# Two-layer sequence model with attention, MLPs and per-role adapters

A Trainium2 kernel in raw Bass, and a series of changes to it. Each change is traced through the code, then its result is given.

The kernel first multiplies pairs of weight matrices into fused matrices, then runs two layers over two halves of the batch: attention, two MLPs streamed in weight groups, and an adapter with normalisation over eight row tiles. For its main matmuls, each fp32 operand is split into a HI part by ACT and a LO part by DVE, and PE sums the three products listed in `PRODUCTS`. SP loads weight lots into the single staging buffer `raw` and tile parameters into `rolep`, and GpSimd prepares constants and zero fills. Every engine runs its own instruction stream, and explicit semaphores with running counts order the reuse of SBUF buffers and PSUM banks between engines.

## The inputs

The reference program's inputs, by name, type and shape:

~~~text
x: float32 [32, 64, 512]
itok_B_17_1546: int32 [32]
itok_B_1_2: int32 [32]
_lenS: int32 [32]
L0_cond_Wq: float32 [512, 512]
L0_cond_Wk: float32 [512, 512]
L0_cond_Wv: float32 [512, 512]
L0_cond_Wp: float32 [512, 512]
L0_cond_bp: float32 [512]
L0_cond_cW1: float32 [512, 2048]
L0_cond_cb1: float32 [2048]
L0_cond_cW2: float32 [2048, 512]
L0_cond_cb2: float32 [512]
L0_cond_mW1: float32 [1024, 2048]
L0_cond_mb1: float32 [2048]
L0_cond_mW2: float32 [2048, 512]
L0_cond_mb2: float32 [512]
L1_cond_W_down: float32 [3, 512, 256]
L1_cond_b_down: float32 [3, 256]
L1_cond_W_up: float32 [3, 256, 512]
L1_cond_b_up: float32 [3, 512]
L1_cond_gamma: float32 [3, 512]
L1_cond_beta: float32 [3, 512]
L2_cond_Wq: float32 [512, 512]
L2_cond_Wk: float32 [512, 512]
L2_cond_Wv: float32 [512, 512]
L2_cond_Wp: float32 [512, 512]
L2_cond_bp: float32 [512]
L2_cond_cW1: float32 [512, 2048]
L2_cond_cb1: float32 [2048]
L2_cond_cW2: float32 [2048, 512]
L2_cond_cb2: float32 [512]
L2_cond_mW1: float32 [1024, 2048]
L2_cond_mb1: float32 [2048]
L2_cond_mW2: float32 [2048, 512]
L2_cond_mb2: float32 [512]
L3_cond_W_down: float32 [3, 512, 256]
L3_cond_b_down: float32 [3, 256]
L3_cond_W_up: float32 [3, 256, 512]
L3_cond_b_up: float32 [3, 512]
L3_cond_ln_w: float32 [3, 512]
L3_cond_ln_b: float32 [3, 512]
~~~

## The kernel

This version passes the check below. Parts that the changes do not touch are left out, as marked.

~~~python
from contextlib import ExitStack
import concourse.bass as bass
from concourse import mybir
F32 = mybir.dt.float32
F32R = mybir.dt.float32r
I32 = mybir.dt.int32
ALU = mybir.AluOpType
ACT = mybir.ActivationFunctionType
AX_X = mybir.AxisListType.X
P = 128
V = 512
KC = V // P
HID = 4 * V
BN = 256
ROLES = 3
BATCHES, SEQ = 32, 64
HALVES = 2
LAYERS = 2
T = BATCHES * SEQ // HALVES
NB = BATCHES // HALVES
TB = 512
NTB = T // TB
TILES = T // P
TPB = TB // P
GH = 256
MC = GH // P
NG = HID // GH
STEPS = NG * NTB
UP_C, UP_M = KC * GH, 2 * KC * GH
DN = MC * V
LOT = UP_M + DN
JOBS = 2 * NG + 4
RP = BN + 3 * V
SCALE = float(V) ** -0.5
EPS = 1e-5
CB1, MB1 = 0, HID // P
BP, CB2, MB2 = 2 * (HID // P), 2 * (HID // P) + KC, 2 * (HID // P) + 2 * KC
NBIAS = 2 * (HID // P) + 3 * KC
HI, LO = 0, 1
PRODUCTS = ((HI, HI), (HI, LO), (LO, HI))
def cond_seq_kernel(nc, x_in, fuse_in, c_in, m_in, down_in, up_in, roles_in, bias_in, codes_in, role_in, out):
    with ExitStack() as ctx:
        def sb(name, shape, dt):
            return ctx.enter_context(nc.sbuf_tensor(name, shape, dt))
        def sem(name):
            return ctx.enter_context(nc.semaphore(name))
        fused = nc.dram_tensor("fused", (2 * LAYERS, P, KC * V), F32, kind="Internal").ap()
# ... lines 48 to 75 left out
        ps = [ctx.enter_context(nc.psum_tensor(f"ps{i}", [P, 512], F32)) for i in range(8)]
# ... lines 77 to 80 left out
        def tmp(s, a, n):
            return acc[:, s * 2048 + a:s * 2048 + a + n]
        xc = [tmp(s, 0, 512).rearrange("p (k t) -> p k t", k=KC) for s in range(2)]
        hp = [tmp(s, 1024, 256) for s in range(2)]
        hg = [tmp(s, 1280, 256) for s in range(2)]
        y = [tmp(s, 1536, 512) for s in range(2)]
        xz = [hs[:, s, :, :, :].rearrange("p l m (k b t) -> p l (m k) b t", k=2, b=4) for s in range(2)]
        t_bank = [[ps[i] for i in (2, 3, 4, 5)], [ps[i] for i in (6, 7, 0, 1)]]
        v_bank = [[ps[0], ps[1]], [ps[2], ps[3]]]
        s_bank, pt_bank = [ps[6], ps[4]], [ps[7], ps[5]]
        a_bank = [[ps[i] for i in (2, 3, 4, 5)], [ps[i] for i in (6, 7, 4, 5)]]
        d_bank, u_bank, h_bank = [ps[6], ps[7]], [ps[0], ps[1], ps[5]], ps[2]
        back_bank = [ps[3], ps[4]] * (TILES // 2 - 1) + [ps[6], ps[7]]
        consts_in = sem("consts_in")
        x_loaded = [sem(f"x_loaded{b}") for b in range(NTB)]
        chunk_loaded = [sem(f"chunk_loaded{k}") for k in range(KC)]
        fuse_loaded = [sem(f"fuse_loaded{n}") for n in range(2 * LAYERS)]
        fuse_hi, fuse_lo, fuse_mm = sem("fuse_hi"), sem("fuse_lo"), sem("fuse_mm")
        fuse_copied, fused_hi, fused_lo = sem("fuse_copied"), sem("fused_hi"), sem("fused_lo")
        fuse_stored = [sem(f"fuse_stored{s}") for s in range(KC)]
        made = sem("made")
        codes_ready, oh_ready = sem("codes_ready"), sem("oh_ready")
        raw_loaded, w_hi, w_lo = sem("raw_loaded"), sem("w_hi"), sem("w_lo")
        xs_hi, xs_lo = sem("xs_hi"), sem("xs_lo")
        t_done, t_hi, t_lo = sem("t_done"), sem("t_hi"), sem("t_lo")
        v_done, v_hi, v_lo = sem("v_done"), sem("v_hi"), sem("v_lo")
        s_done, mx_done, sm_ready, ex_done = sem("s_done"), sem("mx_done"), sem("sm_ready"), sem("ex_done")
        rs_done, ri_done, p_zeroed, p_ready = sem("rs_done"), sem("ri_done"), sem("p_zeroed"), sem("p_ready")
        pt_done, pt_hi, pt_lo = sem("pt_done"), sem("pt_hi"), sem("pt_lo")
        pv_done, a_hi, a_lo = sem("pv_done"), sem("a_hi"), sem("a_lo")
        acc_init = sem("acc_init")
        up_done, h_hi, h_lo, dn_done, acc_done = (sem(n) for n in ("up_done", "h_hi", "h_lo", "dn_done", "acc_done"))
# ... lines 113 to 122 left out
        def job_qk(p): return JOBS * p
        def job_vp(p): return JOBS * p + 1
        def job_c(p, g): return JOBS * p + 2 + g
        def job_m(p, g): return JOBS * p + 2 + NG + g
        def job_d(p): return JOBS * p + 2 + 2 * NG
        def job_u(p): return JOBS * p + 3 + 2 * NG
        rflat = rolep[:, :, :].rearrange("p a b -> p (a b)")
        fuse_raw = [(acc[:, 0:2048], acc[:, 2048:4096]), (rflat[:, 0:2048], raw[:, 0:2048])]
# ... lines 131 to 133 left out
        def fuse_n(n):
            return 2 * (KC + n)
        def hp_n(e): return e + 3
        def b_n(e): return e + 3
        def fused_w(w, part):
            return cT[:, part, w * 2048:(w + 1) * 2048].rearrange("p (k n) -> p k n", k=KC)
        block = ctx.enter_context(nc.Block())
        @block.sync
        def _(sp):
            for k in range(KC):
                for o in range(2):
                    sp.dma_start(fuse_raw[0][o][:, k * V:(k + 1) * V], fuse_in[0, o, :, k * V:(k + 1) * V]).then_inc(chunk_loaded[k], 16)
            for n in range(1, 2 * LAYERS):
                if n >= 2:
                    sp.wait_ge(fuse_lo, fuse_n(n - 2))
                for o in range(2):
                    sp.dma_start(fuse_raw[n % 2][o], fuse_in[n, o]).then_inc(fuse_loaded[n], 16)
                if n == 1:
                    sp.dma_start(bias[:, :, :], bias_in).then_inc(consts_in, 16)
                    sp.dma_start(codes_i[:, :], codes_in).then_inc(consts_in, 16)
                    sp.dma_start(roles[:, :], role_in).then_inc(consts_in, 16)
            for b in range(NTB):
                sp.dma_start(x[:, :, b * TB:(b + 1) * TB], x_in[0, b]).then_inc(x_loaded[b], 16)
            for q in range(KC * 2 * LAYERS):
                sp.wait_ge(fuse_copied, q + 1)
                sp.dma_start(fused[q // KC, :, (q % KC) * V:(q % KC + 1) * V], stage[q % KC]).then_inc(fuse_stored[q % KC], 16)
            for s in range(KC):
                sp.wait_ge(fuse_stored[s], 16 * 2 * LAYERS)
            sp.wait_ge(consts_in, 48)
            def load_job(job, src, n):
                if isinstance(job, int) and job == 2:
                    return
                sp.wait_ge(w_lo, job)
                sp.dma_start(raw[:, 0:n], src).then_inc(raw_loaded, 16)
            def load_role(layer, half, i, cols, loaded):
                sp.nop(nofuse=True)
                for b in range(2):
                    r = sp.value_load(roles[0:1, bass.ds(half * NB + 2 * i + b, 1)], min_val=0, max_val=ROLES - 1)
                    sp.dma_start(rolep[b * SEQ:(b + 1) * SEQ, i % 2, cols],
                                 roles_in[layer, bass.ds(r, 1), cols].to_broadcast([SEQ, cols.stop - cols.start])).then_inc(loaded[i % 2], 16)
            with sp.Fori(0, HALVES) as half:
                for layer in range(LAYERS):
                    p = 2 * half + layer
                    def load_bd(i):
                        sp.wait_ge(hp_done, hp_n(8 * p + i - 2))
                        load_role(layer, half, i, slice(0, BN), bd_loaded)
                    def load_gb(i):
                        sp.wait_ge(b_done, b_n(8 * p + i - 2))
                        load_role(layer, half, i, slice(BN, RP), gb_loaded)
                    def store(i):
                        if layer == 1:
                            sp.wait_ge(b_done, b_n(8 * p + i))
                            sp.dma_start(out[bass.ds(half * T + i * P, P), :], y[i % 2]).then_inc(stored[i % 2], 16)
                    def next_x(b):
                        if layer == 1:
                            sp.wait_ge(xc_done, 8 * p + TPB * (b + 1))
                            sp.nop(nofuse=True)
                            with sp.If(half < HALVES - 1):
                                sp.dma_start(x[:, :, b * TB:(b + 1) * TB], x_in[1, b]).then_inc(x_loaded[b], 16)
                    load_job(job_c(p, 0), c_in[layer, 0], UP_C + DN)
                    for i in range(2):
                        load_bd(i)
                        load_gb(i)
                    with sp.Fori(1, NG) as g:
                        load_job(job_c(p, g), c_in[layer, bass.ds(g, 1)].rearrange("o p n -> p (o n)"), UP_C + DN)
                    with sp.Fori(0, NG) as g:
                        load_job(job_m(p, g), m_in[layer, bass.ds(g, 1)].rearrange("o p n -> p (o n)"), LOT)
                    load_job(job_d(p), down_in[layer], LOT)
                    load_job(job_u(p), up_in[layer], LOT)
                    nxt = 2 * layer
                    load_job(job_qk(p + 1), fused[nxt], 2048)
                    for i in range(2, 5):
                        load_bd(i)
                    load_job(job_vp(p + 1), fused[nxt + 1], 2048)
                    next_x(0)
                    for i in range(TILES):
                        if i == 4:
                            next_x(1)
                        store(i)
                        if i < TILES - 2:
                            load_gb(i + 2)
                        if i < TILES - 5:
                            load_bd(i + 5)
            for s in range(2):
                sp.wait_ge(stored[s], 16 * HALVES * TILES // 2)
        @block.gpsimd
        def _(pool):
            nc.gpsimd.memset(ident[:, :], 0.0).then_inc(made, 1)
            nc.gpsimd.iota(feat[:, :], [[P, KC]], base=0, channel_multiplier=1,
                           allow_small_or_imprecise_dtypes=True).then_inc(made, 1)
            nc.gpsimd.memset(mhalf[:, :], -0.5).then_inc(made, 1)
            pool.wait_ge(made, 1)
            nc.gpsimd.affine_select(out=ident[:, :], in_=ident[:, :], compare_op=ALU.not_equal, fill=1.0,
                                    base=0, pattern=[[-1, P]], channel_multiplier=1).then_inc(made, 1)
            for s in range(2):
                for a, free in ((HI, hp_done), (LO, b_done)):
                    nc.gpsimd.memset(hz[:, s, a, :, 1, :].bitcast(F32), 0.0).then_inc(free, 1)
            with pool.Fori(0, HALVES) as half:
                for layer in range(LAYERS):
                    p = 2 * half + layer
                    pool.wait_ge(xs_lo, 2 * KC * p + 1)
                    pool.wait_ge(oh_ready, LAYERS * KC)
                    pool.nop(nofuse=True)
                    nc.gpsimd.memset(pblk, 0.0).then_inc(p_zeroed, 1)
# ... lines 238 to 261 left out
        def _(pe):
            pe.wait_ge(made, 4)
            def product(out, pairs, start=True, stop=True):
                n, total = 0, 3 * len(pairs)
                for lhs, rhs, wait in pairs:
                    if wait is not None:
                        pe.wait_ge(*wait)
                    for a, b in PRODUCTS:
                        mm = nc.tensor.matmul(out, lhs(a), rhs(b), start=(start and n == 0), stop=(stop and n == total - 1))
                        n += 1
                return mm
            for k in range(KC):
                pe.wait_ge(fuse_lo, 2 * (k + 1))
                u, w = fuse_parts[0]
                for c in range(KC):
                    mm = product(fuse_bank[0][c][:, :], [(lambda a: u[:, a, k * V + c * P:k * V + (c + 1) * P],
                                                          lambda a: w[:, a, k * V:(k + 1) * V], None)], k == 0, k == KC - 1)
                    if k == KC - 1:
                        mm.then_inc(fuse_mm, 1)
            for n in range(1, 2 * LAYERS):
                pe.wait_ge(fuse_lo, fuse_n(n))
# ... lines 283 to 290 left out
            def attention(p, half, layer, b):
                cols = slice(b * TB, (b + 1) * TB)
                if b == 0:
                    pe.wait_ge(w_lo, job_qk(p) + 1)
                for j in range(KC):
                    if b == 0 and j == 2:
                        pe.wait_ge(w_lo, job_vp(p) + 1)
                    if b == 0 and layer == 1 and j in (1, 2):
                        pe.wait_ge(x_back, 8 * half + 4 + j)
                    product(t_bank[b][j][:, :], [
                        (lambda a, k=k: fused_w(0, a)[:, k, j * P:(j + 1) * P], lambda c, k=k: aT[:, c, k, cols],
                         (xs_lo, 8 * p + KC * b + k + 1) if j == 0 else None) for k in range(KC)]).then_inc(t_done, 1)
                    if b == 0 and layer == 1 and j % 2:
                        turn_back(p - 1, half, TILES - 2 + j // 2)
                if b == 0:
                    pe.wait_ge(t_lo, 8 * p + 1)
                def values(i):
                    if b == 1 and i < 2:
                        pe.wait_ge(a_lo, 8 * p + i + 1)
                    if i >= 2:
                        pe.wait_ge(v_lo, 8 * p + TPB * b + i - 1)
                    product(v_bank[b][i % 2][:, :], [
                        (lambda a, k=k: aT[:, a, k, b * TB + i * P:b * TB + (i + 1) * P], lambda c, k=k: fused_w(1, c)[:, k, :], None)
                        for k in range(KC)]).then_inc(v_done, 1)
                def scores():
                    if b == 1:
                        pe.wait_ge(a_lo, 8 * p + 3)
                    elif layer == 1:
                        pe.wait_ge(x_back, 8 * half + TILES - 1)
                    for i in range(TPB):
                        mm = product(s_bank[b][:, i * P:(i + 1) * P], [
                            (lambda a, j=j: hs[:, j // 2, a, j % 2, i * P:(i + 1) * P],
                             lambda c, j=j: aT[:, c, j, b * TB + i * P:b * TB + (i + 1) * P],
                             (t_lo, 8 * p + KC * b + j + 1) if i == 0 else None) for j in range(KC)])
                    mm.then_inc(s_done, 1)
                values(0)
                scores()
# ... lines 328 to 334 left out
                for i in range(TPB):
                    mm = nc.tensor.transpose(pt_bank[b][:, i * P:(i + 1) * P], pblk[:, i, :], ident[:, :])
                mm.then_inc(pt_done, 1)
                values(3)
                pe.wait_ge(pt_lo, 2 * p + b + 1)
                for i in range(TPB):
                    pe.wait_ge(v_lo, 8 * p + TPB * b + i + 1)
                    for f in range(KC):
# ... lines 343 to 345 left out
                        if i == TPB - 1:
                            mm.then_inc(pv_done, 1)
            def up(p, r, kind, g_job, s, b):
                kin = KC * (1 + kind)
                if b == 0:
                    pe.wait_ge(w_lo, g_job + 1)
                for m in range(MC):
                    if not (kind == 0 and isinstance(r, int) and r == 0):
# ... lines 354 to 365 left out
            def down(p, r, kind, s, b):
                base = UP_M if kind else UP_C
                for o in range(KC):
                    if not (kind == 0 and isinstance(r, int) and r == 0):
                        pe.wait_ge(acc_done, 128 * p + 4 * (r - 1) + o + 1)
                    product(ps[2 + o][:, :], [
                        (lambda a, m=m: slot[s][:, a, base + m * V + o * P:base + m * V + (o + 1) * P],
                         lambda c, m=m: hs[:, b, c, m, :],
                         (h_lo, 64 * p + 2 * r + m + 1) if o == 0 else None) for m in range(MC)]).then_inc(dn_done, 1)
            def mlp(p, kind):
# ... lines 376 to 378 left out
                def four(g0, last):
                    for t in range(4):
                        r = first + 2 * g0 + t
                        if not (last and t == 3):
                            n = t + 1
                            up(p, r + 1, kind, job(p, g0 + n // 2), (n // 2) % 2, n % 2)
                        down(p, r, kind, (t // 2) % 2, t % 2)
                if kind == 0:
                    four(0, False)
                    with pe.Fori(1, NG // 2 - 1) as gp:
                        four(2 * gp, False)
                else:
                    with pe.Fori(0, NG // 2 - 1) as gp:
                        four(2 * gp, False)
                four(NG - 2, True)
            def tile_roles(half, i):
                pe.nop(nofuse=True)
                return [pe.value_load(roles[0:1, bass.ds(half * NB + 2 * i + b, 1)], min_val=0, max_val=ROLES - 1)
                        for b in range(2)]
            def front(p, half, i):
                e, s = 8 * p + i, i % 2
                r = tile_roles(half, i)
                if i == 0:
                    pe.wait_ge(w_lo, job_d(p) + 1)
                if i < 2:
                    pe.wait_ge(xz_zeroed, 2 * p + i + 1)
                else:
                    pe.wait_ge(hp_done, hp_n(e - 2))
                pe.wait_ge(xz_lo, e + 1)
                n = 0
                for b in range(2):
                    for k in range(KC):
                        for a, c in PRODUCTS:
                            mm = nc.tensor.matmul(d_bank[s][:, 0:BN], xz[s][:, a, k, b:b + 2, :],
                                                  slot[0][:, c, bass.ds(r[b] * (KC * BN) + k * BN, BN)],
                                                  start=(n == 0), stop=(n == 6 * KC - 1))
                            n += 1
                mm.then_inc(d_done, 1)
                if i >= 3:
                    pe.wait_ge(y_done, e - 2)
                for k in range(KC):
                    mm = nc.tensor.matmul(u_bank[i % 3][:, k * P:(k + 1) * P], xc[s][:, k, :], ident[:, :], start=(k == 0), stop=False)
                mm.then_inc(t1_done, 1)
            def turn_h(p, i):
                e, s = 8 * p + i, i % 2
                pe.wait_ge(hg_done, e + 1)
                if i == 0:
                    pe.wait_ge(acc_done, 128 * p + 128)
                else:
                    pe.wait_ge(hz_lo, e)
                for k in range(2):
                    mm = nc.tensor.transpose(h_bank[:, k * P:(k + 1) * P], hg[s][:, k * P:(k + 1) * P], ident[:, :])
                mm.then_inc(t2_done, 1)
            def adapter_up(p, half, i):
                e, s = 8 * p + i, i % 2
                r = tile_roles(half, i)
                if i == 0:
                    pe.wait_ge(w_lo, job_u(p) + 1)
                pe.wait_ge(hz_lo, e + 1)
                n = 0
                for b in range(2):
                    for k in range(2):
                        for a, c in PRODUCTS:
# ... lines 442 to 444 left out
                            n += 1
                mm.then_inc(u_done, 1)
            def turn_back(p, half, i):
                pe.wait_ge(b_done, b_n(8 * p + i))
                if 2 <= i < TILES - 2:
                    pe.wait_ge(x_back, 8 * half + i - 1)
                for k in range(KC):
                    mm = nc.tensor.transpose(back_bank[i][:, k * P:(k + 1) * P], y[i % 2][:, k * P:(k + 1) * P], ident[:, :])
                mm.then_inc(t3_done, 1)
            with pe.Fori(0, HALVES) as half:
                for layer in range(LAYERS):
# ... lines 456 to 474 left out
        def _(act):
            def split_hi(job, n, dst, *free):
                act.wait_ge(raw_loaded, 16 * (job - 1))
                for w in free:
                    act.wait_ge(*w)
                nc.scalar.activation(dst, raw[:, 0:n], ACT.Copy).then_inc(w_hi, 1)
            def operands(n):
                if n == 0:
                    for k in range(KC):
                        act.wait_ge(chunk_loaded[k], 32)
                        for o in range(2):
                            cols = slice(k * V, (k + 1) * V)
                            nc.scalar.activation(fuse_parts[0][o][:, HI, cols], fuse_raw[0][o][:, cols], ACT.Copy).then_inc(fuse_hi, 1)
                    return
                act.wait_ge(fuse_loaded[n], 32)
                if n >= 2:
                    act.wait_ge(fuse_mm, KC * (n - 1))
                for o in range(2):
                    nc.scalar.activation(fuse_parts[n % 2][o][:, HI, :], fuse_raw[n % 2][o], ACT.Copy).then_inc(fuse_hi, 1)
            def results(n):
                for c in range(KC):
                    q = KC * n + c
                    act.wait_ge(fuse_mm, q + 1)
                    if n >= 2:
                        nc.scalar.activation(cT[:, HI, 2048 * (n - 2) + c * V:2048 * (n - 2) + (c + 1) * V],
                                             fuse_bank[n % 2][c][:, :], ACT.Copy)
                    if n >= 1:
                        act.wait_ge(fuse_stored[c], 16 * n)
                    nc.scalar.activation(stage[c], fuse_bank[n % 2][c][:, :], ACT.Copy).then_inc(fuse_copied, 1)
            def split_block(p, half, layer, b, k):
                if layer == 0:
                    act.wait_ge(x_loaded[b], 16 * (half + 1))
                else:
                    act.wait_ge(x_back, 8 * half + TPB * (b + 1))
                cols = slice(b * TB, (b + 1) * TB)
                nc.scalar.activation(aT[:, HI, k, cols], x[:, k, cols], ACT.Copy).then_inc(xs_hi, 1)
# ... lines 511 to 516 left out
            for k in range(KC):
                split_block(0, 0, 0, 0, k)
            results(3)
            act.wait_ge(consts_in, 48)
            def back(half, i):
                act.wait_ge(t3_done, 8 * half + i + 1)
                nc.scalar.activation(x[:, :, i * P:(i + 1) * P], back_bank[i][:, :].rearrange("p (k t) -> p k t", k=KC),
                                     ACT.Copy).then_inc(x_back, 1)
            def attention(p, half, layer, b):
                cols = slice(b * TB, (b + 1) * TB)
                for j in range(KC):
                    act.wait_ge(t_done, 8 * p + KC * b + j + 1)
                    nc.scalar.activation(hs[:, j // 2, HI, j % 2, :], t_bank[b][j][:, :], ACT.Copy).then_inc(t_hi, 1)
                    if b == 0 and layer == 1 and j % 2:
                        back(half, TILES - 2 + j // 2)
                def values(i):
                    act.wait_ge(v_done, 8 * p + TPB * b + i + 1)
                    nc.scalar.activation(slot[1][:, HI, i * V:(i + 1) * V], v_bank[b][i % 2][:, :], ACT.Copy).then_inc(v_hi, 1)
                values(0)
                if b == 0:
                    for k in range(KC):
                        split_block(p, half, layer, 1, k)
                act.wait_ge(sm_ready, 4 * p + 2 * b + 2)
                nc.scalar.activation(ex, sm, ACT.Exp, scale=SCALE).then_inc(ex_done, 1)
                values(1)
                values(2)
                act.wait_ge(pt_done, 2 * p + b + 1)
                nc.scalar.activation(slot[1][:, HI, 2048:2560], pt_bank[b][:, :], ACT.Copy).then_inc(pt_hi, 1)
                values(3)
                for f in range(KC):
                    act.wait_ge(pv_done, 8 * p + KC * b + f + 1)
                    nc.scalar.activation(aT[:, HI, f, cols], a_bank[b][f][:, :], ACT.Identity,
                                         bias=bias[:, layer, BP + f:BP + f + 1]).then_inc(a_hi, 1)
                if b == 0:
                    split_hi(job_c(p, 0), UP_C + DN, slot[0][:, HI, 0:UP_C + DN])
            def hidden(p, layer, kind, r, g, b):
                for m in range(MC):
# ... lines 554 to 564 left out
            def mlp(p, layer, kind):
                n = LOT if kind else UP_C + DN
                job = job_m if kind else job_c
                first = STEPS * kind
                def group(g, s, nxt, first_c=False):
                    r = first + 2 * g
                    hidden(p, layer, kind, r, g, 0)
                    if nxt:
                        free = (pv_done, 8 * p + 8) if first_c else (dn_done, 128 * p + 4 * r)
                        split_hi(job(p, g + 1), n, slot[1 - s][:, HI, 0:n], free)
                    elif kind == 0:
                        split_hi(job_m(p, 0), LOT, slot[0][:, HI, 0:LOT], (dn_done, 128 * p + 4 * r))
                    else:
                        split_hi(job_d(p), LOT, slot[0][:, HI, 0:LOT], (dn_done, 128 * p + 4 * r))
                    hidden(p, layer, kind, r + 1, g, 1)
# ... lines 580 to 591 left out
            with act.Fori(0, HALVES) as half:
                for layer in range(LAYERS):
# ... lines 594 to 603 left out
                    def split_x(i):
                        e, s = 8 * p + i, i % 2
                        act.wait_ge(xc_done, e + 1)
                        if i < 2:
                            act.wait_ge(dn_done, 128 * p + 124 + 4 * i)
                        else:
                            act.wait_ge(d_done, e - 1)
                        nc.scalar.activation(xz[s][:, HI, :, 0:3:2, :], xc[s].rearrange("p k (b t) -> p k b t", b=2),
                                             ACT.Copy).then_inc(xz_hi, 1)
                    def gelu_h(i):
                        act.wait_ge(hp_done, hp_n(8 * p + i))
                        nc.scalar.activation(hg[i % 2], hp[i % 2], ACT.Gelu).then_inc(hg_done, 1)
                    def split_h(i):
                        act.wait_ge(t2_done, 8 * p + i + 1)
                        nc.scalar.activation(hz[:, i % 2, HI, :, 0:3:2, :], h_bank[:, 0:BN].rearrange("p (k b t) -> p k b t", k=2, b=2),
                                             ACT.Copy).then_inc(hz_hi, 1)
                    def fused_hi_part(q):
                        act.wait_ge(raw_loaded, 16 * (job_qk(p + 1) + q // 2 - 1))
                        nc.scalar.activation(cT[:, HI, 1024 * q:1024 * (q + 1)], raw[:, 1024 * (q % 2):1024 * (q % 2 + 1)],
                                             ACT.Copy).then_inc(w_hi if q % 2 else fused_hi, 1)
                    split_x(0)
                    split_x(1)
# ... lines 626 to 653 left out
        def _(dve):
            def minus(out, a, hi):
                return nc.vector.tensor_tensor(out, a, hi.bitcast(F32), ALU.subtract)
            def split_lo(job, n, dst):
                dve.wait_ge(w_hi, job - 1)
                minus(dst[:, LO, :], raw[:, 0:n], dst[:, HI, :]).then_inc(w_lo, 1)
            def operands(n):
                if n == 0:
                    for k in range(KC):
                        for o in range(2):
                            dve.wait_ge(fuse_hi, 2 * k + o + 1)
                            u, cols = fuse_parts[0][o], slice(k * V, (k + 1) * V)
                            minus(u[:, LO, cols], fuse_raw[0][o][:, cols], u[:, HI, cols]).then_inc(fuse_lo, 1)
                    return
                for o in range(2):
                    dve.wait_ge(fuse_hi, fuse_n(n) - 1 + o)
                    u = fuse_parts[n % 2][o]
                    minus(u[:, LO, :], fuse_raw[n % 2][o], u[:, HI, :]).then_inc(fuse_lo, 1)
            def results(n):
                for c in range(KC):
                    dve.wait_ge(fuse_copied, KC * n + c + 1)
                    cols = slice(2048 * (n - 2) + c * V, 2048 * (n - 2) + (c + 1) * V)
                    mm = minus(cT[:, LO, cols], fuse_bank[n % 2][c][:, :], cT[:, HI, cols])
                    mm.then_inc(w_lo if c == KC - 1 else fused_lo, 1)
            operands(0)
            operands(1)
# ... lines 680 to 689 left out
            results(2)
            def split_block(p, b, k):
                dve.wait_ge(xs_hi, 8 * p + KC * b + k + 1)
                cols = slice(b * TB, (b + 1) * TB)
                minus(aT[:, LO, k, cols], x[:, k, cols], aT[:, HI, k, cols]).then_inc(xs_lo, 1)
            for k in range(KC):
                split_block(0, 0, k)
            results(3)
            def attention(p, layer, b):
                cols = slice(b * TB, (b + 1) * TB)
                for j in range(KC):
                    dve.wait_ge(t_hi, 8 * p + KC * b + j + 1)
                    minus(hs[:, j // 2, LO, j % 2, :], t_bank[b][j][:, :], hs[:, j // 2, HI, j % 2, :]).then_inc(t_lo, 1)
                def values(i):
                    dve.wait_ge(v_hi, 8 * p + TPB * b + i + 1)
                    minus(slot[1][:, LO, i * V:(i + 1) * V], v_bank[b][i % 2][:, :], slot[1][:, HI, i * V:(i + 1) * V]).then_inc(v_lo, 1)
                values(0)
                if b == 0:
                    for k in range(KC):
                        split_block(p, 1, k)
                diag = [s_bank[b][h * SEQ:(h + 1) * SEQ, :].rearrange("p (i h k) -> p i h k", i=TPB, h=2)[:, :, h, :] for h in range(2)]
                rows = [slice(h * SEQ, (h + 1) * SEQ) for h in range(2)]
                dve.wait_ge(s_done, 2 * p + b + 1)
                for h in range(2):
                    nc.vector.tensor_reduce(mx[rows[h], :], diag[h], AX_X, ALU.max).then_inc(mx_done, 1)
                for h in range(2):
                    dve.wait_ge(mx_done, 4 * p + 2 * b + h + 1)
                    nc.vector.tensor_tensor(sm[rows[h], :, :], diag[h], mx[rows[h], :].unsqueeze(2).to_broadcast([SEQ, TPB, SEQ]),
                                            ALU.subtract).then_inc(sm_ready, 1)
# ... lines 719 to 729 left out
                dve.wait_ge(pt_hi, 2 * p + b + 1)
                minus(slot[1][:, LO, 2048:2560], pt_bank[b][:, :], slot[1][:, HI, 2048:2560]).then_inc(pt_lo, 1)
                values(3)
                for f in range(KC):
# ... lines 734 to 738 left out
            def hidden(p, r, b):
                for m in range(MC):
                    dve.wait_ge(h_hi, 64 * p + 2 * r + m + 1)
                    minus(hs[:, b, LO, m, :], hraw[:, m, :], hs[:, b, HI, m, :]).then_inc(h_lo, 1)
            def add(p, kind, r, b):
                for o in range(KC):
                    dve.wait_ge(dn_done, 128 * p + 4 * r + o + 1)
                    dst = (x[:, o, :] if kind else accv[:, o, :])[:, b * TB:(b + 1) * TB]
                    nc.vector.tensor_tensor(dst, ps[2 + o][:, :], dst, ALU.add).then_inc(acc_done, 1)
            def mlp(p, kind):
# ... lines 749 to 751 left out
                hidden(p, first, 0)
                def group(g, s, nxt):
                    r = first + 2 * g
                    if nxt:
# ... lines 756 to 770 left out
            with dve.Fori(0, HALVES) as half:
                for layer in range(LAYERS):
# ... lines 773 to 777 left out
                    for b in range(NTB):
# ... lines 779 to 781 left out
                        for o in range(KC):
# ... lines 783 to 785 left out
                            dve.wait_ge(c_hi, 8 * p + KC * b + o + 1)
                            minus(cTv[:, LO, o, cols], accv[:, o, cols], cTv[:, HI, o, cols]).then_inc(c_lo, 1)
                    mlp(p, 1)
                    def clip(i):
                        if i >= 2:
                            dve.wait_ge(t1_done, 8 * p + i - 1)
                        nc.vector.tensor_scalar(xc[i % 2], x[:, :, i * P:(i + 1) * P], 0.0, 1.0, ALU.max, ALU.min).then_inc(xc_done, 1)
                    def split_x(i):
                        s = i % 2
                        dve.wait_ge(xz_hi, 8 * p + i + 1)
                        minus(xz[s][:, LO, :, 0:3:2, :], xc[s].rearrange("p k (b t) -> p k b t", b=2), xz[s][:, HI, :, 0:3:2, :]).then_inc(xz_lo, 1)
                    def params(i):
                        return 32 * (4 * p + i // 2 + 1)
                    def h_bias(i):
                        dve.wait_ge(bd_loaded[i % 2], params(i))
                        dve.wait_ge(d_done, 8 * p + i + 1)
                        if i >= 2:
                            dve.wait_ge(hg_done, 8 * p + i - 1)
                        nc.vector.tensor_tensor(hp[i % 2], d_bank[i % 2][:, 0:BN], rolep[:, i % 2, 0:BN], ALU.add).then_inc(hp_done, 1)
                    def split_h(i):
                        s = i % 2
                        dve.wait_ge(hz_hi, 8 * p + i + 1)
                        minus(hz[:, s, LO, :, 0:3:2, :], h_bank[:, 0:BN].rearrange("p (k b t) -> p k b t", k=2, b=2),
                              hz[:, s, HI, :, 0:3:2, :]).then_inc(hz_lo, 1)
                    def row_stats(i):
                        e, s = 8 * p + i, i % 2
                        dve.wait_ge(gb_loaded[s], params(i))
                        dve.wait_ge(u_done, e + 1)
                        if i >= 2:
                            if layer == 0:
                                dve.wait_ge(t3_done, 8 * half + i - 1)
                            else:
                                dve.wait_ge(stored[s], 16 * (4 * half + i // 2))
                        nc.vector.tensor_tensor(y[s], u_bank[i % 3][:, :], rolep[:, s, BN:BN + V], ALU.add).then_inc(y_done, 1)
                        dve.wait_ge(y_done, e + 1)
                        nc.vector.bn_stats(stats[:, s, :], y[s]).then_inc(st_done, 1)
                        dve.wait_ge(st_done, e + 1)
                        dve.nop(nofuse=True)
                        nc.vector.bn_aggr(mv[:, s, :], stats[:, s, :]).then_inc(ag_done, 1)
                        dve.wait_ge(ag_done, e + 1)
                        nc.vector.tensor_scalar(veps[:, s, :], mv[:, s, 1:2], EPS, None, ALU.add).then_inc(ve_done, 1)
                    def normalise(i):
                        s = i % 2
                        dve.wait_ge(rstd_done, 8 * p + i + 1)
                        nc.vector.tensor_scalar(y[s], y[s], mv[:, s, 0:1], rstd[:, s, :], ALU.subtract, ALU.mult).then_inc(yn_done, 1)
                    def fused_lo_part(q):
                        if q % 2:
                            dve.wait_ge(w_hi, job_qk(p + 1) + q // 2 - 1)
                        else:
                            dve.wait_ge(fused_hi, 2 * p + q // 2 + 1)
                        minus(cT[:, LO, 1024 * q:1024 * (q + 1)], raw[:, 1024 * (q % 2):1024 * (q % 2 + 1)],
                              cT[:, HI, 1024 * q:1024 * (q + 1)]).then_inc(w_lo if q % 2 else fused_lo, 1)
                    dve.wait_ge(acc_done, 128 * p + 124)
                    clip(0)
                    split_x(0)
                    clip(1)
                    add(p, 1, 2 * STEPS - 1, 1)
                    split_x(1)
                    h_bias(0)
                    clip(2)
                    split_x(2)
                    dve.wait_ge(w_hi, job_u(p) - 1)
                    minus(slot[1][:, LO, 0:LOT // 2], raw[:, 0:LOT // 2], slot[1][:, HI, 0:LOT // 2])
                    h_bias(1)
                    split_h(0)
                    minus(slot[1][:, LO, LOT // 2:LOT], raw[:, LOT // 2:LOT], slot[1][:, HI, LOT // 2:LOT]).then_inc(w_lo, 1)
                    for i in range(TILES):
                        if i >= 1:
                            row_stats(i - 1)
                        if i + 3 < TILES:
                            if i + 3 == TPB:
                                dve.wait_ge(acc_done, 128 * p + 128)
                            clip(i + 3)
                            split_x(i + 3)
                        if i >= 1:
# ... lines 861 to 878 left out
def _chunks(w):
    import numpy as np
    r, n = w.shape
    return np.ascontiguousarray(w.reshape(r // P, P, n).transpose(1, 0, 2).reshape(P, -1))
def kernel(**inputs):
# ... lines 884 to 889 left out
    def groups(w1, w2):
        return np.stack([np.concatenate([_chunks(w1[:, g * GH:(g + 1) * GH]), _chunks(w2[g * GH:(g + 1) * GH])], 1)
                         for g in range(NG)])
    def columns(b):
        return b.reshape(-1, P).T
# ... lines 895 to 910 left out
    args = [nc.dram_tensor(n, v.shape, mybir.dt.from_np(v.dtype), kind="ExternalInput").ap() for n, v in arrays.items()]
    args.append(nc.dram_tensor("out", (BATCHES * SEQ, V), F32, kind="ExternalOutput").ap())
# ... lines 913 to 916 left out
~~~

## The check

Each version is built for the chip and then run in the instruction-level simulator with its race detector on. The run must end, and the outputs must be finite and agree with the reference within bounds. A version can fail by a data race (a PSUM bank conflict among them), a semaphore race, a deadlock, NaN or inf, wrong values, a read of memory that it has not written, or a refusal by the build. The simulator fills memory that was never written with NaN and refuses most reads of bytes that still belong to an earlier tile.

## Change 1, to the kernel above

~~~diff
--- before.py
+++ after.py
@@ -844,11 +844,9 @@
                     h_bias(0)
                     clip(2)
                     split_x(2)
-                    dve.wait_ge(w_hi, job_u(p) - 1)
-                    minus(slot[1][:, LO, 0:LOT // 2], raw[:, 0:LOT // 2], slot[1][:, HI, 0:LOT // 2])
+                    split_lo(job_u(p), LOT, slot[1][:, :, 0:LOT])
                     h_bias(1)
                     split_h(0)
-                    minus(slot[1][:, LO, LOT // 2:LOT], raw[:, LOT // 2:LOT], slot[1][:, HI, LOT // 2:LOT]).then_inc(w_lo, 1)
                     for i in range(TILES):
                         if i >= 1:
                             row_stats(i - 1)
~~~

The change replaces the two half-length subtractions that fill the LO part of `slot[1]` for `job_u` with one `split_lo` call placed before `h_bias(1)`. Two things are to be checked: whether the `w_hi` wait in `split_lo` covers all of `raw` and `slot[1]` HI that the subtraction reads, and whether the earlier `w_lo` increment keeps its count and follows the last read of `raw`.

With `NG` = 8 and `JOBS` = 20, `job_u(p)` is 20p + 19. `split_lo` opens with `dve.wait_ge(w_hi, job - 1)`, the same count at the same spot as the deleted wait. `split_hi` makes one Copy over `raw[:, 0:n]` and raises `w_hi` with it, so the count stands for a whole lot. The upper 1536 columns of `slot[1]` LO are now written before `h_bias(1)`. Their last readers are the matmuls of the final `down`, and `add(p, 1, 2 * STEPS - 1, 1)`, earlier on DVE, has waited for `dn_done` up to 128p + 128. Both the read and the write are covered.

The deleted code raised `w_lo` once, on the second subtraction. `split_lo` also raises it once, on the one subtraction over all 3072 columns. `h_bias` and `split_h` raise `hp_done` and `hz_lo`, so `w_lo` still goes from 20p + 19 to 20p + 20. SP's `load_job(job_qk(p + 1), ...)` waits for exactly 20p + 20 before rewriting `raw`. DVE's waits keep their order, so no circle arises.

Verdict: it passes the check.

Result: the version passed the check.

## Change 2, to the kernel above

This one passes the check and is taken as given; a later change starts from it.

~~~diff
--- before.py
+++ after.py
@@ -300,8 +300,8 @@
                     product(t_bank[b][j][:, :], [
                         (lambda a, k=k: fused_w(0, a)[:, k, j * P:(j + 1) * P], lambda c, k=k: aT[:, c, k, cols],
                          (xs_lo, 8 * p + KC * b + k + 1) if j == 0 else None) for k in range(KC)]).then_inc(t_done, 1)
-                    if b == 0 and layer == 1 and j % 2:
-                        turn_back(p - 1, half, TILES - 2 + j // 2)
+                    if b == 0 and layer == 1 and j in (1, 2):
+                        turn_back(p - 1, half, TILES - 3 + j)
                 if b == 0:
                     pe.wait_ge(t_lo, 8 * p + 1)
                 def values(i):
@@ -398,6 +398,12 @@
             def front(p, half, i):
                 e, s = 8 * p + i, i % 2
                 r = tile_roles(half, i)
+                pe.wait_ge(xc_done, e + 1)
+                if i >= 3:
+                    pe.wait_ge(y_done, e - 2)
+                for k in range(KC):
+                    mm = nc.tensor.matmul(u_bank[i % 3][:, k * P:(k + 1) * P], xc[s][:, k, :], ident[:, :], start=(k == 0), stop=False)
+                mm.then_inc(t1_done, 1)
                 if i == 0:
                     pe.wait_ge(w_lo, job_d(p) + 1)
                 if i < 2:
@@ -414,11 +420,6 @@
                                                   start=(n == 0), stop=(n == 6 * KC - 1))
                             n += 1
                 mm.then_inc(d_done, 1)
-                if i >= 3:
-                    pe.wait_ge(y_done, e - 2)
-                for k in range(KC):
-                    mm = nc.tensor.matmul(u_bank[i % 3][:, k * P:(k + 1) * P], xc[s][:, k, :], ident[:, :], start=(k == 0), stop=False)
-                mm.then_inc(t1_done, 1)
             def turn_h(p, i):
                 e, s = 8 * p + i, i % 2
                 pe.wait_ge(hg_done, e + 1)
@@ -527,15 +528,18 @@
                 for j in range(KC):
                     act.wait_ge(t_done, 8 * p + KC * b + j + 1)
                     nc.scalar.activation(hs[:, j // 2, HI, j % 2, :], t_bank[b][j][:, :], ACT.Copy).then_inc(t_hi, 1)
-                    if b == 0 and layer == 1 and j % 2:
-                        back(half, TILES - 2 + j // 2)
+                    if b == 0 and layer == 1 and j in (1, 2):
+                        back(half, TILES - 3 + j)
+                if b == 0:
+                    split_block(p, half, layer, 1, 0)
+                    split_block(p, half, layer, 1, 1)
                 def values(i):
                     act.wait_ge(v_done, 8 * p + TPB * b + i + 1)
                     nc.scalar.activation(slot[1][:, HI, i * V:(i + 1) * V], v_bank[b][i % 2][:, :], ACT.Copy).then_inc(v_hi, 1)
                 values(0)
                 if b == 0:
-                    for k in range(KC):
-                        split_block(p, half, layer, 1, k)
+                    split_block(p, half, layer, 1, 2)
+                    split_block(p, half, layer, 1, 3)
                 act.wait_ge(sm_ready, 4 * p + 2 * b + 2)
                 nc.scalar.activation(ex, sm, ACT.Exp, scale=SCALE).then_inc(ex_done, 1)
                 values(1)
@@ -700,13 +704,16 @@
                 for j in range(KC):
                     dve.wait_ge(t_hi, 8 * p + KC * b + j + 1)
                     minus(hs[:, j // 2, LO, j % 2, :], t_bank[b][j][:, :], hs[:, j // 2, HI, j % 2, :]).then_inc(t_lo, 1)
+                if b == 0:
+                    split_block(p, 1, 0)
+                    split_block(p, 1, 1)
                 def values(i):
                     dve.wait_ge(v_hi, 8 * p + TPB * b + i + 1)
                     minus(slot[1][:, LO, i * V:(i + 1) * V], v_bank[b][i % 2][:, :], slot[1][:, HI, i * V:(i + 1) * V]).then_inc(v_lo, 1)
                 values(0)
                 if b == 0:
-                    for k in range(KC):
-                        split_block(p, 1, k)
+                    split_block(p, 1, 2)
+                    split_block(p, 1, 3)
                 diag = [s_bank[b][h * SEQ:(h + 1) * SEQ, :].rearrange("p (i h k) -> p i h k", i=TPB, h=2)[:, :, h, :] for h in range(2)]
                 rows = [slice(h * SEQ, (h + 1) * SEQ) for h in range(2)]
                 dve.wait_ge(s_done, 2 * p + b + 1)
~~~

## Change 3, on top of change 2

~~~diff
--- before.py
+++ after.py
@@ -300,8 +300,8 @@
                     product(t_bank[b][j][:, :], [
                         (lambda a, k=k: fused_w(0, a)[:, k, j * P:(j + 1) * P], lambda c, k=k: aT[:, c, k, cols],
                          (xs_lo, 8 * p + KC * b + k + 1) if j == 0 else None) for k in range(KC)]).then_inc(t_done, 1)
-                    if b == 0 and layer == 1 and j in (1, 2):
-                        turn_back(p - 1, half, TILES - 3 + j)
+                    if b == 0 and layer == 1 and j % 2:
+                        turn_back(p - 1, half, TILES - 2 + j // 2)
                 if b == 0:
                     pe.wait_ge(t_lo, 8 * p + 1)
                 def values(i):
@@ -851,11 +851,9 @@
                     h_bias(0)
                     clip(2)
                     split_x(2)
-                    dve.wait_ge(w_hi, job_u(p) - 1)
-                    minus(slot[1][:, LO, 0:LOT // 2], raw[:, 0:LOT // 2], slot[1][:, HI, 0:LOT // 2])
+                    split_lo(job_u(p), LOT, slot[1][:, :, 0:LOT])
                     h_bias(1)
                     split_h(0)
-                    minus(slot[1][:, LO, LOT // 2:LOT], raw[:, LOT // 2:LOT], slot[1][:, HI, LOT // 2:LOT]).then_inc(w_lo, 1)
                     for i in range(TILES):
                         if i >= 1:
                             row_stats(i - 1)
~~~

The change returns PE's last `turn_back` to `j == 3`, leaving ACT's `back` at `j == 2`, and merges the two `job_u` LO subtractions into one `split_lo`. Two things are to be checked: whether PE can reach `t3_done` for the last tile while ACT waits for it before the `j == 3` copy, and whether `split_lo` signals `w_lo` once, after all of `slot[1]` LO is written.

At `j == 2`, ACT's `back(half, TILES - 3 + j)` handles tile 7 and waits for `t3_done` at 8 * half + 8. PE raises that count in `turn_back` at `j == 3`, after the `j == 3` product. That product has `None` for its operand waits because `j` is not 0, and the `x_back` line covers only `j in (1, 2)`. It writes `ps[5]`, last used as `u_bank[2]` for tile 5. `row_stats(5)` read that bank ahead of `row_stats(6)`, and `turn_back` for tile 6, at `j == 1`, has already waited for tile 6's `b_done`. For tile 7, `turn_back` waits only for `b_done`, as it did one product earlier in the version it starts from. PE therefore reaches `t3_done` while ACT stands in `back`, and ACT then goes on to the `j == 3` Copy.

`split_lo(job_u(p), LOT, slot[1][:, :, 0:LOT])` keeps the wait `w_hi` >= 20p + 18 and issues one subtraction over 3072 columns. Its completion carries the only `w_lo` increment, to 20p + 20, the count that `load_job(job_qk(p + 1), ...)` awaits. The upper columns are free, since the preceding `add` waited for `dn_done` 128p + 128.

Verdict: it passes the check.

Result: the version passed the check.

## Change 4, on top of change 3

~~~diff
--- before.py
+++ after.py
@@ -300,8 +300,8 @@
                     product(t_bank[b][j][:, :], [
                         (lambda a, k=k: fused_w(0, a)[:, k, j * P:(j + 1) * P], lambda c, k=k: aT[:, c, k, cols],
                          (xs_lo, 8 * p + KC * b + k + 1) if j == 0 else None) for k in range(KC)]).then_inc(t_done, 1)
-                    if b == 0 and layer == 1 and j % 2:
-                        turn_back(p - 1, half, TILES - 2 + j // 2)
+                    if b == 0 and layer == 1 and j in (1, 2):
+                        turn_back(p - 1, half, TILES - 3 + j)
                 if b == 0:
                     pe.wait_ge(t_lo, 8 * p + 1)
                 def values(i):
@@ -527,6 +527,9 @@
                 cols = slice(b * TB, (b + 1) * TB)
                 for j in range(KC):
                     act.wait_ge(t_done, 8 * p + KC * b + j + 1)
+                    if b == 0 and j == 2:
+                        for s in range(KC):
+                            act.wait_ge(fuse_stored[s], 16 * 2 * LAYERS)
                     nc.scalar.activation(hs[:, j // 2, HI, j % 2, :], t_bank[b][j][:, :], ACT.Copy).then_inc(t_hi, 1)
                     if b == 0 and layer == 1 and j in (1, 2):
                         back(half, TILES - 3 + j)
~~~

The change moves PE's last `turn_back` to `j == 2` and makes ACT wait for all four `fuse_stored` semaphores before its `j == 2` copy into `hs` in block 0. Two things are to be checked: whether each `fuse_stored[s]` reaches `16 * 2 * LAYERS` without any later ACT instruction, and whether `turn_back` and `back` take the last two tiles in an order that satisfies their `t3_done` waits.

SP's loop over `q` has 16 trips, and `q % KC` gives each `fuse_stored[s]` four stores of 16, which is the awaited 64. Trip `q` waits for `fuse_copied` >= q + 1, a count raised by `results`. `results(3)` raises the last four, and its own waits for `fuse_stored[c]` >= 48 show that three rounds are already stored. It stands ahead of `with act.Fori(0, HALVES) as half:`, just as the store loop stands ahead of SP's own `Fori`. When ACT reaches `j == 2`, every copy that a store needs has been issued, so the stores complete without a later ACT instruction. In later passes the counts already stand at 64.

PE takes tile 6 at `j == 1` and tile 7 at `j == 2`, the order in which ACT calls `back`. After the `j == 2` product PE raises `t3_done` to 8 * half + 8, and ACT waits for it after its `j == 2` Copy. In the version it starts from, ACT stood in this same `back` while PE awaited tile 7's `b_done` after the `j == 3` product. That product's `t_done`, 8p + 4, serves ACT's `j == 3` Copy, which lies behind `back`, so moving `turn_back` ahead of it closes no circle.

Verdict: it passes the check.

Result: the version passed the check.
